# A change to a kernel

A Trainium2 kernel in Tile for eight cores. Each change is traced through the code before it is run; then its result is given, and at the end why.

## The inputs

From the reference program:

~~~python
kernel_name = 'mk_rec_standalone_d1_rec_r8_756f7b'
_drawn_inputs = setup_float32
def setup_float32(seed: int=0):
    np.random.seed(seed)
    _w = jnp.asarray
    def _rec_inputs():
        import jax
        import jax.numpy as jnp
        _rk = jax.random.key(0)
        r_x = -7.10856e-05 + 0.999911 * jax.random.normal(jax.random.fold_in(_rk, 1), (512, 512, 64), jnp.float32)
        return r_x
    r_x = _rec_inputs()
    def _L0_rec_setup():
        import jax, jax.numpy as jnp
        import numpy as np
        B, DIM, C = (256, 512, 64)
        INTER = DIM // 4
        EPS = 1e-05
        key = jax.random.key(0)
        ks = jax.random.split(key, 14)
        def n(k, shape, scale=0.05):
            return jax.random.normal(k, shape, dtype=jnp.float32) * scale
        return {'x': jax.random.normal(ks[0], (B, DIM, C), dtype=jnp.float32), 'W1': n(ks[1], (C, INTER, DIM)), 'b1': n(ks[2], (C, INTER)), 'g1': 1.0 + n(ks[3], (C, INTER)), 'be1': n(ks[4], (C, INTER)), 'm1': n(ks[5], (C, INTER)), 'v1': jax.random.uniform(ks[6], (C, INTER), dtype=jnp.float32, minval=0.5, maxval=1.5), 'W2': n(ks[7], (C, DIM, INTER)), 'b2': n(ks[8], (C, DIM)), 'g2': 1.0 + n(ks[9], (C, DIM)), 'be2': n(ks[10], (C, DIM)), 'm2': n(ks[11], (C, DIM)), 'v2': jax.random.uniform(ks[12], (C, DIM), dtype=jnp.float32, minval=0.5, maxval=1.5)}
    _L0_rec_all = _L0_rec_setup()
    _L0_rec_in = {k: v for k, v in _L0_rec_all.items() if k in ('W1', 'b1', 'g1', 'be1', 'm1', 'v1', 'W2', 'b2', 'g2', 'be2', 'm2', 'v2')}
    del _L0_rec_all
    return {'r_x': r_x, 'L0_rec_W1': _L0_rec_in['W1'], 'L0_rec_b1': _L0_rec_in['b1'], 'L0_rec_g1': _L0_rec_in['g1'], 'L0_rec_be1': _L0_rec_in['be1'], 'L0_rec_m1': _L0_rec_in['m1'], 'L0_rec_v1': _L0_rec_in['v1'], 'L0_rec_W2': _L0_rec_in['W2'], 'L0_rec_b2': _L0_rec_in['b2'], 'L0_rec_g2': _L0_rec_in['g2'], 'L0_rec_be2': _L0_rec_in['be2'], 'L0_rec_m2': _L0_rec_in['m2'], 'L0_rec_v2': _L0_rec_in['v2']}
def setup_float32(seed=0):
    import zlib
    import numpy as np
    out = dict(_drawn_inputs(seed))
    spreads = {}
    factors = {'L0_rec_b1': 5.659,
     'L0_rec_g1': 4.965,
     'L0_rec_be1': 5.899,
     'L0_rec_m1': 5.697,
     'L0_rec_g2': 200.0,
     'L0_rec_be2': 24.268,
     'L0_rec_v2': 21.836}
    for name, (base, spread) in spreads.items():
        noise = np.random.default_rng([zlib.crc32(name.encode()), seed]).standard_normal(out[name].shape)
        drawn = base * np.exp(spread * noise) if base else spread * noise
        out[name] = jnp.asarray(drawn.astype(out[name].dtype))
    for name, factor in factors.items():
        out[name] = (out[name] * factor).astype(out[name].dtype)
    return out
def setup_inputs():
    return {k: jnp.asarray(v).astype(jnp.bfloat16) for k, v in setup_float32(0).items()}
~~~

## The kernel

This version passes the check below.

~~~python
from contextlib import ExitStack
from concourse import bass, mybir
from concourse.kernels.custom_comms.operand import get_peer_info
from concourse.libnrt import ArmIdentity
from concourse.masks import make_identity
BF = mybir.dt.bfloat16
F32 = mybir.dt.float32
ACT = mybir.ActivationFunctionType
ALU = mybir.AluOpType
EPS = 1e-5
AXES = ("core_a", "core_b", "hbm")
def input_shard_spec():
    spec = {"r_x": (None, None, AXES)}
    for n in ("W1", "W2"):
        spec["L0_rec_" + n] = (AXES, None, None)
    for n in ("b1", "g1", "be1", "m1", "v1", "b2", "g2", "be2", "m2", "v2"):
        spec["L0_rec_" + n] = (AXES, None)
    return spec
def kernel(tc, ins, outs):
    nc = tc.nc
    ET = mybir.EngineType
    pid = nc.partition_id(engines=[ET.SP, ET.DVE])
    x = ins["r_x"]
    p = {k[len("L0_rec_"):]: v for k, v in ins.items() if k != "r_x"}
    out = outs[0]
    NC = 8
    NJ = 4
    NQ = 4
    NSLOT = 5
    NCH = NJ * NQ
    arms = [ArmIdentity(k, n=128) for k in range(128)]
    by_logical = {a.logical: a for a in arms}
    def credit_table():
        rows = []
        for a in arms:
            row, used = [], 0
            if a.logical % 8 == 0:
                for r in (4, 5, 6, 7, 1, 2, 3):
                    to = by_logical[a.logical + r]
                    free = get_peer_info(a.pa, to.pa).peer_dma_mask & ~used
                    bit = free & -free
                    used |= bit
                    row.append((int(to), bit.bit_length() - 1))
            rows.append(tuple(row))
        return tuple(rows)
    table = credit_table()
    with ExitStack() as es:
        const = es.enter_context(tc.tile_pool(name="const", bufs=1))
        raw = es.enter_context(tc.tile_pool(name="raw", bufs=4))
        work = es.enter_context(tc.tile_pool(name="work", bufs=2))
        ypool = es.enter_context(tc.tile_pool(name="ypool", bufs=5))
        opool = es.enter_context(tc.tile_pool(name="opool", bufs=3))
        tp = es.enter_context(tc.psum_pool(name="tp", bufs=3))
        hp = es.enter_context(tc.psum_pool(name="hp", bufs=2))
        yp = es.enter_context(tc.psum_pool(name="yp", bufs=3))
        recv = [const.tile([128, 7, 128, 8], BF, name=f"recv{s}") for s in range(NSLOT)]
        W1n = raw.tile([128, NC, 512], BF, name="W1n", tag="raw")
        xn = [raw.tile([128, 512, NC], BF, name="x0", tag="raw")]
        W2n = raw.tile([128, NQ, NC, 128], BF, name="W2n", tag="raw")
        prm = const.tile([40, 5, 128], BF, name="prm")
        ident = const.tile([128, 128], BF, name="ident")
        make_identity(nc, ident[:])
        w1v = p["W1"][:, :, :].rearrange("c i d -> i c d")
        w2v = p["W2"][:, :, :].rearrange("c (q d) i -> d q c i", d=128)
        def load_w1(c0):
            nc.sync.dma_start(out=W1n[:, c0:c0 + 2, :], in_=w1v[:, c0:c0 + 2, :])
        def load_w2(q):
            nc.sync.dma_start(out=W2n[:, q, :, :], in_=w2v[:, q, :, :])
        with tc.manual_schedule(engines={ET.SP, ET.Activation}):
            for n, nm in enumerate(("v", "g", "b", "m", "be")):
                nc.scalar.dma_start(out=prm[32:40, n, :], in_=p[nm + "1"][:, :])
                nc.gpsimd.dma_start(
                    out=prm[0:32, n, :], in_=p[nm + "2"][:, :].flatten().rearrange("(r e) -> r e", e=128)
                )
            nc.sync.dma_start(out=xn[0][:, 0:256, :], in_=x[0:128, 0:256, :])
            nc.sync.dma_start(out=xn[0][:, 256:512, :], in_=x[0:128, 256:512, :])
            load_w1(0)
            load_w1(2)
            load_w2(0)
            load_w1(4)
            load_w1(6)
            for q in range(1, NQ):
                load_w2(q)
        identf = const.tile([128, 128], F32, name="identf")
        sel = const.tile([32, NQ, 128], BF, name="sel")
        mask = const.tile([32, NC], BF, name="mask")
        selc = const.tile([32, NQ], BF, name="selc")
        epsc = const.tile([40, 1], F32, name="epsc")
        st = const.tile([40, 2, 128], F32, name="st")
        sq = const.tile([40, 128], F32, name="sq")
        tmp = const.tile([40, 128], F32, name="tmpf")
        rs = const.tile([40, 128], F32, name="rs")
        hilo = const.tile([32, 2, 128], BF, name="hilo")
        t2 = const.tile([32, 2, NC, 128], BF, name="t2")
        stT = const.tile([128, 2, 40], F32, name="stT")
        W1T = const.tile([128, NC, 4, 128], BF, name="W1T")
        W2T = const.tile([128, NQ, NC, 128], BF, name="W2T")
        warm = const.tile([128, 512], BF, name="warm")
        dmy = const.tile([40, 1], F32, name="dmy")
        def w1_pair(c0):
            t = tp.tile([128, 2, 4, 128], BF, name="w1t", tag="tp")
            for c in range(2):
                for k in range(4):
                    nc.tensor.transpose(t[:, c, k, :], W1n[:, c0 + c, k * 128:(k + 1) * 128], ident[:])
            nc.vector.tensor_copy(W1T[:, c0:c0 + 2, :, :], t[:])
        def w2_scale(q, eng):
            for c in range(NC):
                s = stT[:, 0, c * NQ + q:c * NQ + q + 1]
                eng.tensor_scalar_mul(W2n[:, q, c, :], W2n[:, q, c, :], s)
        def w2_turn(q):
            t = tp.tile([128, NC, 128], BF, name="w2t", tag="tp")
            for c in range(NC):
                nc.tensor.transpose(t[:, c, :], W2n[:, q, c, :], ident[:])
            nc.vector.tensor_copy(W2T[:, q, :, :], t[:])
        def x_part(j, xT, c0, k0, act=False):
            t = tp.tile([128, 4, 2, 128], BF, name="xt", tag="tp")
            for c in range(4):
                for k in range(2):
                    d = slice((k0 + k) * 128, (k0 + k + 1) * 128)
                    nc.tensor.transpose(t[:, c, k, :], xn[j][:, d, c0 + c], ident[:])
            if act:
                nc.scalar.copy(xT[:, :, k0:k0 + 2, :], t[:])
            else:
                nc.vector.tensor_copy(xT[:, :, k0:k0 + 2, :], t[:])
        def hidden_mm(xT, c0):
            ph = hp.tile([128, 2, 128], F32, name="ph", tag="h")
            for c in range(2):
                for k in range(4):
                    nc.tensor.matmul(
                        ph[:, c, :], W1T[:, c0 + c, k, :], xT[:, c0 % 4 + c, k, :], start=(k == 0), stop=(k == 3)
                    )
            return ph
        def hidden_act(ph, hT, c0):
            for c in range(2):
                cc = 32 + c0 + c
                nc.scalar.activation(
                    hT[:, c0 + c, :], ph[:, c, :], ACT.Relu,
                    bias=stT[:, 1, cc:cc + 1], scale=stT[:, 0, cc:cc + 1],
                )
        def second(hT, y, q):
            for c0 in (0, 4):
                py = yp.tile([128, 4, 128], F32, name="py", tag="y")
                for n in range(2):
                    nc.tensor.matmul(py[:], sel[:, q, :], t2[:, n, c0:c0 + 4, :], start=(n == 0), stop=False)
                for c in range(4):
                    nc.tensor.matmul(
                        py[:, c, :], hT[:, c0 + c, :], W2T[:, q, c0 + c, :], start=False, stop=(c == 3)
                    )
                d = slice(q % 2 * 128, q % 2 * 128 + 128)
                nc.scalar.activation(y[:, d, c0:c0 + 4].rearrange("p d c -> p c d"), py[:], ACT.Sigmoid)
        ys = {}
        def new_y(j, h):
            ys[j, h] = ypool.tile([128, 256, NC], BF, name="y", tag="y")
            return ys[j, h]
        cc = es.enter_context(
            tc.collective(
                replica_groups=[list(range(8))], shared_outs=[r[:] for r in recv], sems=NCH + 1 + NSLOT
            )
        )
        got, credits = cc.sems[:NCH + 1], cc.sems[NCH + 1:]
        def inc_total(arm, base):
            return sum(
                get_peer_info(by_logical[base + r].pa, arm.pa).peer_dma_mask.bit_count() for r in range(1, 8)
            )
        def send(k, d0, nd, sem):
            j, q = divmod(k, NQ)
            s = k % NSLOT
            for arm in tc.SwitchCoreId([ET.Pool], n=128):
                rank = arm.logical % 8
                base = arm.logical - rank
                if rank == 0:
                    if k == 0 and d0 == 0:
                        cc.wait_entry_barrier(synchronizes=[recv[0][:]])
                    if k >= NSLOT:
                        cc.wait_inc(credits[s], 1, block_collective=True)
                    cc.wait_inc(sem, inc_total(arm, base), acquire=[recv[s][:, :, d0:d0 + nd, :]])
                else:
                    if k >= NSLOT:
                        cc.wait_inc(credits[s], 1, acquire=[recv[s][:]], block_collective=True)
                    to = by_logical[base].pa
                    info = get_peer_info(arm.pa, to)
                    dy = q % 2 * 128 + d0
                    cc.remote_dma(
                        recv[s][:, rank - 1, d0:d0 + nd, :].rearrange("p d c -> p (d c)"),
                        ys[j, q // 2][:, dy:dy + nd, :].rearrange("p d c -> p (d c)"),
                        remote_sem=sem, pid=to.pnc, routing_id=to.rid,
                        dma_engine_mask=info.peer_dma_mask,
                    )
        def assemble(k, half):
            j, q = divmod(k, NQ)
            s = k % NSLOT
            with tc.If(pid == 0):
                d = slice(half * 64, half * 64 + 64)
                dy = q % 2 * 128 + half * 64
                o = opool.tile([128, 64, 64], BF, name="o", tag="o")
                nc.vector.tensor_copy(o[:, :, 0:8], ys[j, q // 2][:, dy:dy + 64, :])
                nc.vector.tensor_copy(
                    o[:, :, 8:64].rearrange("p d (r c) -> p r d c", c=8), recv[s][:, :, d, :]
                )
                d0 = q * 128 + half * 64
                nc.sync.dma_start(out=out[j * 128:(j + 1) * 128, d0:d0 + 64, :], in_=o[:])
        xT = [work.tile([128, 4, 4, 128], BF, name="xT", tag="xT") for _ in range(2)]
        hT = work.tile([128, NC, 128], BF, name="hT", tag="hT")
        y0 = new_y(0, 0)
        with tc.manual_schedule(engines={ET.PE, ET.DVE, ET.Activation}):
            nc.vector.memset(warm[:], 0.0)
            nc.vector.memset(epsc[:], EPS)
            nc.scalar.activation(dmy[:], epsc[:], ACT.Sqrt)
            nc.vector.tensor_copy(identf[:], ident[:])
            nc.vector.tensor_reduce(
                mask[:], ident[0:32, 0:32].rearrange("r (c q) -> r c q", q=NQ), axis=mybir.AxisListType.X, op=ALU.max
            )
            nc.vector.tensor_reduce(
                selc[:], ident[0:32, 0:32].rearrange("r (c q) -> r q c", q=NQ), axis=mybir.AxisListType.X, op=ALU.max
            )
            nc.vector.tensor_copy(sel[:], selc[:, :, None].to_broadcast([32, NQ, 128]))
            wp = yp.tile([128, 512], F32, name="wp", tag="y")
            for _ in range(9):
                nc.tensor.matmul(wp[:], warm[:, 0:128], warm[:], start=True, stop=True)
            x_part(0, xT[0], 0, 0)
            x_part(0, xT[1], 4, 0, act=True)
            nc.scalar.activation(sq[:], prm[:, 0, :], ACT.Sqrt, bias=epsc[:])
            nc.scalar.preload_act_table(ACT.Sigmoid)
            x_part(0, xT[0], 0, 2)
            x_part(0, xT[1], 4, 2, act=True)
            w1_pair(0)
            w1_pair(2)
            nc.vector.reciprocal(rs[:], sq[:])
            nc.vector.tensor_tensor(st[:, 0, :], rs[:], prm[:, 1, :], op=ALU.mult)
            nc.vector.tensor_tensor(tmp[:], prm[:, 2, :], prm[:, 3, :], op=ALU.subtract)
            nc.vector.tensor_tensor(tmp[:], tmp[:], st[:, 0, :], op=ALU.mult)
            nc.vector.tensor_tensor(st[:, 1, :], tmp[:], prm[:, 4, :], op=ALU.add)
            nc.vector.tensor_copy(hilo[:, 0, :], st[0:32, 1, :])
            nc.vector.tensor_tensor(hilo[:, 1, :], st[0:32, 1, :], hilo[:, 0, :], op=ALU.subtract)
            for n in range(2):
                nc.vector.tensor_tensor(
                    t2[:, n, :, :], hilo[:, n:n + 1, :].to_broadcast([32, NC, 128]),
                    mask[:, :, None].to_broadcast([32, NC, 128]), op=ALU.mult,
                )
            ph0 = hidden_mm(xT[0], 0)
            pst = yp.tile([128, 2, 40], F32, name="pst", tag="y")
            for n in range(2):
                nc.tensor.transpose(pst[:, n, :], st[:, n, :], identf[0:40, 0:40])
            nc.vector.tensor_copy(stT[:], pst[:])
            w2_scale(0, nc.gpsimd)
            hidden_act(ph0, hT, 0)
            hidden_act(hidden_mm(xT[0], 2), hT, 2)
            w1_pair(4)
            hidden_act(hidden_mm(xT[1], 4), hT, 4)
            w2_turn(0)
            w1_pair(6)
            hidden_act(hidden_mm(xT[1], 6), hT, 6)
            second(hT, y0, 0)
            for q in range(1, NQ):
                w2_scale(q, nc.vector)
                w2_turn(q)
                if q == 2:
                    y0 = new_y(0, 1)
                second(hT, y0, q)
        def load_x(j):
            t = raw.tile([128, 512, NC], BF, name=f"x{j}", tag="raw")
            nc.sync.dma_start(out=t[:], in_=x[j * 128:(j + 1) * 128, :, :])
            xn.append(t)
        for j in range(1, NJ):
            load_x(j)
        def block(j):
            hT = work.tile([128, NC, 128], BF, name="hT", tag="hT")
            for c0 in (0, 4):
                xT = work.tile([128, 4, 4, 128], BF, name="xT", tag="xT")
                x_part(j, xT, c0, 0)
                x_part(j, xT, c0, 2)
                for c in (c0, c0 + 2):
                    hidden_act(hidden_mm(xT, c), hT, c)
            for q in range(NQ):
                if q % 2 == 0:
                    y = new_y(j, q // 2)
                second(hT, y, q)
        send(0, 0, 64, got[NCH])
        send(0, 64, 64, got[0])
        for k in range(1, NQ):
            send(k, 0, 128, got[k])
        assemble(0, 0)
        assemble(0, 1)
        block(1)
        for k in range(1, NCH):
            if k >= NQ:
                send(k, 0, 128, got[k])
            if k + NSLOT - 1 < NCH:
                s = (k - 1) % NSLOT
                cc.remote_sem_update_broadcast(credits[s], signals=table, release=[recv[s][:]])
            assemble(k, 0)
            assemble(k, 1)
            if k == 3:
                block(2)
            if k == 7:
                block(3)
~~~

## The check

Each version is built for the chip and then run in the instruction-level simulator with its race detector on. The run must end, and the outputs must be finite and agree with the reference within bounds. A version can fail by a data race, a semaphore race, a deadlock, NaN or inf, wrong values, a read of memory that it has not written, or a refusal by the build. The simulator fills memory that was never written with NaN and refuses most reads of bytes that still belong to an earlier tile. Tile gives a tile its slot at its first write; tiles of one tag take their slots in the order in which the code first writes them, while other ready work may be reordered; a deadlock over slots is found when the kernel is built.

## Change 1, to the kernel above

~~~diff
--- before.py
+++ after.py
@@ -19,7 +19,8 @@
 def kernel(tc, ins, outs):
     nc = tc.nc
     ET = mybir.EngineType
-    pid = nc.partition_id(engines=[ET.SP, ET.DVE])
+    with tc.manual_schedule(engines={ET.SP, ET.DVE}):
+        pid = nc.partition_id(engines=[ET.SP, ET.DVE])
     x = ins["r_x"]
     p = {k[len("L0_rec_"):]: v for k, v in ins.items() if k != "r_x"}
     out = outs[0]
@@ -54,59 +55,64 @@
         hp = es.enter_context(tc.psum_pool(name="hp", bufs=2))
         yp = es.enter_context(tc.psum_pool(name="yp", bufs=3))
         recv = [const.tile([128, 7, 128, 8], BF, name=f"recv{s}") for s in range(NSLOT)]
+        xn = [raw.tile([128, 512, NC], BF, name="x0", tag="raw")]
         W1n = raw.tile([128, NC, 512], BF, name="W1n", tag="raw")
-        xn = [raw.tile([128, 512, NC], BF, name="x0", tag="raw")]
         W2n = raw.tile([128, NQ, NC, 128], BF, name="W2n", tag="raw")
         prm = const.tile([40, 5, 128], BF, name="prm")
         ident = const.tile([128, 128], BF, name="ident")
-        make_identity(nc, ident[:])
         w1v = p["W1"][:, :, :].rearrange("c i d -> i c d")
         w2v = p["W2"][:, :, :].rearrange("c (q d) i -> d q c i", d=128)
         def load_w1(c0):
             nc.sync.dma_start(out=W1n[:, c0:c0 + 2, :], in_=w1v[:, c0:c0 + 2, :])
         def load_w2(q):
             nc.sync.dma_start(out=W2n[:, q, :, :], in_=w2v[:, q, :, :])
-        with tc.manual_schedule(engines={ET.SP, ET.Activation}):
-            for n, nm in enumerate(("v", "g", "b", "m", "be")):
-                nc.scalar.dma_start(out=prm[32:40, n, :], in_=p[nm + "1"][:, :])
-                nc.gpsimd.dma_start(
+        def load_p(eng, nm, layer):
+            n = ("v", "g", "b", "m", "be").index(nm)
+            if layer == 1:
+                eng.dma_start(out=prm[32:40, n, :], in_=p[nm + "1"][:, :])
+            else:
+                eng.dma_start(
                     out=prm[0:32, n, :], in_=p[nm + "2"][:, :].flatten().rearrange("(r e) -> r e", e=128)
                 )
+        with tc.manual_schedule(engines={ET.SP, ET.Activation, ET.Pool}):
             nc.sync.dma_start(out=xn[0][:, 0:256, :], in_=x[0:128, 0:256, :])
+            for nm, layer in (("v", 2), ("v", 1), ("g", 2), ("b", 2), ("m", 2)):
+                load_p(nc.scalar, nm, layer)
+            make_identity(nc, ident[:])
+            for nm, layer in (("g", 1), ("b", 1), ("m", 1), ("be", 1), ("be", 2)):
+                load_p(nc.gpsimd, nm, layer)
             nc.sync.dma_start(out=xn[0][:, 256:512, :], in_=x[0:128, 256:512, :])
             load_w1(0)
             load_w1(2)
+            load_w1(4)
             load_w2(0)
-            load_w1(4)
             load_w1(6)
             for q in range(1, NQ):
                 load_w2(q)
         identf = const.tile([128, 128], F32, name="identf")
-        sel = const.tile([32, NQ, 128], BF, name="sel")
-        mask = const.tile([32, NC], BF, name="mask")
-        selc = const.tile([32, NQ], BF, name="selc")
-        epsc = const.tile([40, 1], F32, name="epsc")
+        sel = const.tile([64, NQ, 128], BF, name="sel")
+        mask = const.tile([64, NC], BF, name="mask")
+        selc = const.tile([64, NQ], BF, name="selc")
         st = const.tile([40, 2, 128], F32, name="st")
         sq = const.tile([40, 128], F32, name="sq")
         tmp = const.tile([40, 128], F32, name="tmpf")
-        rs = const.tile([40, 128], F32, name="rs")
-        hilo = const.tile([32, 2, 128], BF, name="hilo")
-        t2 = const.tile([32, 2, NC, 128], BF, name="t2")
+        hilo = const.tile([64, 128], BF, name="hilo")
+        t2 = const.tile([64, NC, 128], BF, name="t2")
         stT = const.tile([128, 2, 40], F32, name="stT")
         W1T = const.tile([128, NC, 4, 128], BF, name="W1T")
         W2T = const.tile([128, NQ, NC, 128], BF, name="W2T")
         warm = const.tile([128, 512], BF, name="warm")
-        dmy = const.tile([40, 1], F32, name="dmy")
         def w1_pair(c0):
             t = tp.tile([128, 2, 4, 128], BF, name="w1t", tag="tp")
             for c in range(2):
                 for k in range(4):
                     nc.tensor.transpose(t[:, c, k, :], W1n[:, c0 + c, k * 128:(k + 1) * 128], ident[:])
             nc.vector.tensor_copy(W1T[:, c0:c0 + 2, :, :], t[:])
-        def w2_scale(q, eng):
-            for c in range(NC):
-                s = stT[:, 0, c * NQ + q:c * NQ + q + 1]
-                eng.tensor_scalar_mul(W2n[:, q, c, :], W2n[:, q, c, :], s)
+        def w2_scale(q):
+            s = stT[:, 0, 0:32].rearrange("p (c q) -> p q c", q=NQ)[:, q, :]
+            nc.vector.tensor_tensor(
+                W2n[:, q, :, :], W2n[:, q, :, :], s[:, :, None].to_broadcast([128, NC, 128]), op=ALU.mult
+            )
         def w2_turn(q):
             t = tp.tile([128, NC, 128], BF, name="w2t", tag="tp")
             for c in range(NC):
@@ -140,8 +146,7 @@
         def second(hT, y, q):
             for c0 in (0, 4):
                 py = yp.tile([128, 4, 128], F32, name="py", tag="y")
-                for n in range(2):
-                    nc.tensor.matmul(py[:], sel[:, q, :], t2[:, n, c0:c0 + 4, :], start=(n == 0), stop=False)
+                nc.tensor.matmul(py[:], sel[:, q, :], t2[:, c0:c0 + 4, :], start=True, stop=False)
                 for c in range(4):
                     nc.tensor.matmul(
                         py[:, c, :], hT[:, c0 + c, :], W2T[:, q, c0 + c, :], start=False, stop=(c == 3)
@@ -204,55 +209,55 @@
         y0 = new_y(0, 0)
         with tc.manual_schedule(engines={ET.PE, ET.DVE, ET.Activation}):
             nc.vector.memset(warm[:], 0.0)
-            nc.vector.memset(epsc[:], EPS)
-            nc.scalar.activation(dmy[:], epsc[:], ACT.Sqrt)
+            nc.scalar.preload_act_table(ACT.Sigmoid)
             nc.vector.tensor_copy(identf[:], ident[:])
             nc.vector.tensor_reduce(
-                mask[:], ident[0:32, 0:32].rearrange("r (c q) -> r c q", q=NQ), axis=mybir.AxisListType.X, op=ALU.max
+                mask[:], ident[0:64, 0:64].rearrange("r (n c q) -> r c n q", n=2, q=NQ),
+                axis=mybir.AxisListType.XY, op=ALU.max,
             )
             nc.vector.tensor_reduce(
-                selc[:], ident[0:32, 0:32].rearrange("r (c q) -> r q c", q=NQ), axis=mybir.AxisListType.X, op=ALU.max
-            )
-            nc.vector.tensor_copy(sel[:], selc[:, :, None].to_broadcast([32, NQ, 128]))
+                selc[:], ident[0:64, 0:64].rearrange("r (c q) -> r q c", q=NQ),
+                axis=mybir.AxisListType.X, op=ALU.max,
+            )
+            nc.vector.tensor_copy(sel[:], selc[:, :, None].to_broadcast([64, NQ, 128]))
             wp = yp.tile([128, 512], F32, name="wp", tag="y")
-            for _ in range(9):
-                nc.tensor.matmul(wp[:], warm[:, 0:128], warm[:], start=True, stop=True)
+            def warm_up(n):
+                for _ in range(n):
+                    nc.tensor.matmul(wp[:], warm[:, 0:128], warm[:], start=True, stop=True)
+            warm_up(9)
             x_part(0, xT[0], 0, 0)
             x_part(0, xT[1], 4, 0, act=True)
-            nc.scalar.activation(sq[:], prm[:, 0, :], ACT.Sqrt, bias=epsc[:])
-            nc.scalar.preload_act_table(ACT.Sigmoid)
             x_part(0, xT[0], 0, 2)
-            x_part(0, xT[1], 4, 2, act=True)
+            x_part(0, xT[1], 4, 2)
             w1_pair(0)
-            w1_pair(2)
-            nc.vector.reciprocal(rs[:], sq[:])
-            nc.vector.tensor_tensor(st[:, 0, :], rs[:], prm[:, 1, :], op=ALU.mult)
+            nc.gpsimd.tensor_scalar(sq[:], prm[:, 0, :], EPS, -0.5, op0=ALU.add, op1=ALU.pow)
+            nc.vector.tensor_tensor(st[:, 0, :], sq[:], prm[:, 1, :], op=ALU.mult)
             nc.vector.tensor_tensor(tmp[:], prm[:, 2, :], prm[:, 3, :], op=ALU.subtract)
             nc.vector.tensor_tensor(tmp[:], tmp[:], st[:, 0, :], op=ALU.mult)
             nc.vector.tensor_tensor(st[:, 1, :], tmp[:], prm[:, 4, :], op=ALU.add)
-            nc.vector.tensor_copy(hilo[:, 0, :], st[0:32, 1, :])
-            nc.vector.tensor_tensor(hilo[:, 1, :], st[0:32, 1, :], hilo[:, 0, :], op=ALU.subtract)
-            for n in range(2):
-                nc.vector.tensor_tensor(
-                    t2[:, n, :, :], hilo[:, n:n + 1, :].to_broadcast([32, NC, 128]),
-                    mask[:, :, None].to_broadcast([32, NC, 128]), op=ALU.mult,
-                )
             ph0 = hidden_mm(xT[0], 0)
             pst = yp.tile([128, 2, 40], F32, name="pst", tag="y")
             for n in range(2):
                 nc.tensor.transpose(pst[:, n, :], st[:, n, :], identf[0:40, 0:40])
             nc.vector.tensor_copy(stT[:], pst[:])
-            w2_scale(0, nc.gpsimd)
             hidden_act(ph0, hT, 0)
+            w1_pair(2)
             hidden_act(hidden_mm(xT[0], 2), hT, 2)
+            w2_scale(0)
             w1_pair(4)
             hidden_act(hidden_mm(xT[1], 4), hT, 4)
             w2_turn(0)
+            nc.vector.tensor_copy(hilo[0:32, :], st[0:32, 1, :])
+            nc.vector.tensor_tensor(hilo[32:64, :], st[0:32, 1, :], hilo[0:32, :], op=ALU.subtract)
+            nc.gpsimd.tensor_tensor(
+                t2[:], hilo[:, None, :].to_broadcast([64, NC, 128]),
+                mask[:, :, None].to_broadcast([64, NC, 128]), op=ALU.mult,
+            )
             w1_pair(6)
             hidden_act(hidden_mm(xT[1], 6), hT, 6)
             second(hT, y0, 0)
             for q in range(1, NQ):
-                w2_scale(q, nc.vector)
+                w2_scale(q)
                 w2_turn(q)
                 if q == 2:
                     y0 = new_y(0, 1)
@@ -265,32 +270,37 @@
             load_x(j)
         def block(j):
             hT = work.tile([128, NC, 128], BF, name="hT", tag="hT")
-            for c0 in (0, 4):
-                xT = work.tile([128, 4, 4, 128], BF, name="xT", tag="xT")
-                x_part(j, xT, c0, 0)
-                x_part(j, xT, c0, 2)
-                for c in (c0, c0 + 2):
-                    hidden_act(hidden_mm(xT, c), hT, c)
+            y = None
+            for n in range(4):
+                c0 = n // 2 * 4
+                if n % 2 == 0:
+                    xT = work.tile([128, 4, 4, 128], BF, name="xT", tag="xT")
+                x_part(j, xT, c0, n % 2 * 2)
+                if n % 2 == 1:
+                    for c in (c0, c0 + 2):
+                        hidden_act(hidden_mm(xT, c), hT, c)
+                if n < 3:
+                    yield
             for q in range(NQ):
                 if q % 2 == 0:
                     y = new_y(j, q // 2)
                 second(hT, y, q)
+            yield
         send(0, 0, 64, got[NCH])
         send(0, 64, 64, got[0])
         for k in range(1, NQ):
             send(k, 0, 128, got[k])
-        assemble(0, 0)
-        assemble(0, 1)
-        block(1)
-        for k in range(1, NCH):
-            if k >= NQ:
-                send(k, 0, 128, got[k])
-            if k + NSLOT - 1 < NCH:
-                s = (k - 1) % NSLOT
-                cc.remote_sem_update_broadcast(credits[s], signals=table, release=[recv[s][:]])
-            assemble(k, 0)
-            assemble(k, 1)
-            if k == 3:
-                block(2)
-            if k == 7:
-                block(3)
+        with tc.manual_schedule(engines={ET.PE, ET.DVE, ET.Activation, ET.SP}):
+            for k in range(NCH):
+                j = k // NQ
+                if k % NQ == 0 and j + 1 < NJ:
+                    steps = block(j + 1)
+                if k >= NQ:
+                    send(k, 0, 128, got[k])
+                if 1 <= k < NCH - NSLOT + 1:
+                    s = (k - 1) % NSLOT
+                    cc.remote_sem_update_broadcast(credits[s], signals=table, release=[recv[s][:]])
+                assemble(k, 0)
+                assemble(k, 1)
+                if j + 1 < NJ:
+                    next(steps)
~~~

### Trace

1. Hunks in order.
 - `partition_id` goes inside `manual_schedule` for SP and DVE.
 - `x0` is declared before `W1n`. Parameter loads are split over ACT and Pool, Pool becomes manual, and `load_w1(4)` moves before `load_w2(0)`.
 - `sel`, `mask`, `selc`, `hilo` and `t2` go to 64 partitions. `epsc`, `rs` and `dmy` disappear.
 - `w2_scale` becomes one broadcast multiply. `second` uses one matmul of depth 64.
 - The Sqrt activation becomes a Pool `tensor_scalar` with `pow`. `hilo` and `t2` are built later, `t2` on Pool. `w1_pair(2)` moves down.
 - `block` becomes a generator stepped after each `assemble`, in a manual section over PE, DVE, ACT and SP.

2. Parameter coverage: are all ten pieces of `prm` written? ACT loads v2, v1, g2, b2, m2. Pool loads g1, b1, m1, be1, be2. The index `("v", "g", "b", "m", "be").index(nm)` matches the reads of `prm[:, 0, :]` to `prm[:, 4, :]`. Rows 0:32 and 32:40 are written for all five, so no byte of `prm` stays NaN.

3. Raw slots: the tag has four. First writes are now `x0`, `W1n`, `W2n`, x1; x2 then takes the slot of `x0`, and x3 that of `W1n`. Only the first compute section reads those two, and it waits for neither x2 nor x3, so no slot cycle forms. The order of `load_w1(4)` and `load_w2(0)` touches different bytes.

4. Selection masks. `ident[0:64, 0:64]` split as `(n c q)` with n=2, q=4 gives c=8. The max over n and q leaves `mask[r, c]` = 1 where (r mod 32)//4 = c, shape [64, 8]. `selc` has c=16 and leaves 1 where r mod 4 = q. For r=37, r mod 32 = 5: c=1, q=1, the same as r=5. High and low rows therefore carry the same selection.

5. Does the depth-64 matmul equal the old two? `t2[r, c, :] = hilo[r, :] * mask[r, c]`, and `sel[r, q, :]` picks r mod 4 = q. For q=1, c=1 the rows r=5 and r=37 contribute hi + lo. Operands start at partition 0 with 64 rows. The output is 4*128 fp32 = 2048 bytes, one bank, and `start=True` covers all of it; the later `start=False` matmuls then add. The sum is the old one.

6. `hilo[32:64, :]` is written from `st[0:32, 1, :]` and `hilo[0:32, :]`. Is the partition shift legal? Both SBUF inputs start in quadrant 0, so the Trainium skill's VectorE page on two inputs in different quadrants does not describe a hang here; its model treats inputs and output separately, and 32 is a quadrant start. The preceding copy fills `hilo[0:32]`. The Pool product reads all 64 rows at the same partitions it writes, and everything is in SBUF.

7. Pool `tensor_scalar`: `(v + EPS) ** -0.5` from bf16 `prm` into fp32 `sq`, 40 rows. Both are SBUF, which suits an engine without a PSUM port. The variance is positive (at least 0.5 for layer 1, and 21.8 times that for layer 2), so no NaN arises. `st[:, 0, :] = sq * g` then equals the old reciprocal of a square root times g. Whether Pool takes `pow` as a scalar op is not stated by the Trainium skill; this remains a modest build risk.

8. `w2_scale`: `stT[:, 0, 0:32]` viewed as `p (c q) -> p q c`, then q, gives column c*4+q, the column the old scalar used. The broadcast shape is [128, 8, 128], equal to `W2n[:, q, :, :]`. The in-place pattern is identical on input and output. Mixed bf16 and fp32 operands are accepted elsewhere, as in the `st` product.

9. Order in the first manual section, by hand. PE: three `tp` tiles, the fourth after DVE copies the first, then `w1_pair(0)`, then `ph0`, then the `pst` transposes. DVE copies `x_part` results and W1T, then forms `st`, waiting on Pool. Pool's `tensor_scalar` needs only ACT's v loads, and nothing from DVE. Next DVE copies `stT` and ACT drains `ph0`. `hidden_mm(xT[1], 4)` needs the first `hp` slot, already drained. `w2_turn(0)` follows `w2_scale(0)`. `hilo` precedes `t2`, and `t2` precedes `second`. Can a send sit before `t2` on Pool? `send(0, ...)` reads `ys[0, 0]`, which depends on `t2`, so it cannot. In `yp`, `wp`, `pst` and the first `py` fill three slots; `wp` has no reader and frees after its matmuls.

10. The generator's count. At k=0, 1, 2 `next` ends at the yields for n=0, 1, 2. At k=3, n=3 does not yield; the four `second` calls run and the last `yield` is met. Four calls, four yields, no StopIteration. At k=4 and k=8 a new generator starts; at k=12 `j + 1 < NJ` is false and none is stepped. `y` is reset on q=0 and 2. `hT` and `xT` each alternate over two slots, and readers of the older tile come earlier in PE order.

11. Is y present before it is sent? Block 1 finishes at k=3; `send(4)` is traced at k=4. Block 3 finishes at k=11, before `send(12)`. With `ypool` at five, `y(2,1)` is the sixth tile and takes the slot of `y(0,0)` at k=7, long after sends and assembles 0 and 1. `y(3,1)` takes that of `y(1,0)` at k=11, after k=4 and 5.

12. Credits. The old test `k + NSLOT - 1 < NCH` means k<12; the new one is 1<=k<12. Eleven broadcasts release recv for sends 5 to 15, with `s = (k - 1) % NSLOT`: k=1 gives slot 0 for send 5, k=11 gives slot 0 for send 15. Each carries `release=[recv[s][:]]` after both halves of `assemble(k-1)`, so a remote write cannot meet an unread slot.

13. Can the new DVE order make a cycle across cores? On rank 0, `assemble(k)` waits for `got[k]`, hence for the peers' `send(k)`. That needs the broadcast at k-4, which needs `assemble(k-5)`. Peers' block steps wait on their own Pool sends, with the same backward credits. Could Pool place `send(8)` before the broadcast of k=4? `send(8)` reads `ys[2, 0]`, written at k=7 behind `assemble(7)` on DVE through `x_part`, so the older broadcast is ready far earlier. Sends 5 to 7 use only broadcasts 1 to 3, ready once assembles 0 to 2 are done, and their y follows `assemble(2)` on DVE. No cycle appears.

14. SP in manual order: each output DMA waits for its DVE copies; `load_x` is traced before and depends on nothing later. Three `o` slots are released by those DMAs. `tc.If(pid == 0)` uses only DVE and SP, both holding `pid`.

15. Weighing. No certain fault was found. The riskiest new access is the remote reuse of `recv` under interleaved blocks, closed by `release=[recv[s][:]]` after `assemble(k-1)`. The remaining doubt lies in builder acceptance of Pool `pow` and of `tc.If` in a manual section. The forecast is a pass.

Verdict before the run: it passes the check (chance of passing: 81 in 100).

### Result

The version was refused by the build.

~~~text
AssertionError: tensor_scalar on nc.gpsimd: op0=add and op1=pow must each be one of bypass, add, subtract, mult, max, min, is_equal, is_gt, is_ge, is_le, is_lt, the Pool engine's TENSOR_SCALAR op set (neuron-cc: NCC_IXCG966 "Instruction engine check failed (Pool)"; a bit-vector op pair is a Vector-engine-only form there, NCC_IBIR766). not_equal and the bit-vector ops run on nc.vector.tensor_scalar; divide, pow, mod and abs_max on neither engine's tensor_scalar
~~~

## Trying a fix

The message refuses the pair `op0=add`, `op1=pow` of a `tensor_scalar` on `nc.gpsimd`. `add` is in the listed set and `pow` is not; the last line excludes `pow` on both engines' `tensor_scalar`, so moving the call to `nc.vector` is no cure. The change set this off with `nc.gpsimd.tensor_scalar(sq[:], prm[:, 0, :], EPS, -0.5, ...)`, the only `pow` printed; step 7 left it as a doubt. A repair must supply 1/sqrt(v + EPS) on all 40 rows before `st[:, 0, :]`. The Sqrt activation with bias `epsc`, then the vector `reciprocal`, did so in the passing version. The Sigmoid preload has to follow that Sqrt, so it moves there. The rest of the change stays.

~~~diff
--- before.py
+++ after.py
@@ -94,4 +94,6 @@
         mask = const.tile([64, NC], BF, name="mask")
         selc = const.tile([64, NQ], BF, name="selc")
+        epsc = const.tile([40, 1], F32, name="epsc")
+        rs = const.tile([40, 128], F32, name="rs")
         st = const.tile([40, 2, 128], F32, name="st")
         sq = const.tile([40, 128], F32, name="sq")
@@ -210,5 +212,5 @@
         with tc.manual_schedule(engines={ET.PE, ET.DVE, ET.Activation}):
             nc.vector.memset(warm[:], 0.0)
-            nc.scalar.preload_act_table(ACT.Sigmoid)
+            nc.vector.memset(epsc[:], EPS)
             nc.vector.tensor_copy(identf[:], ident[:])
             nc.vector.tensor_reduce(
@@ -231,6 +233,8 @@
             x_part(0, xT[1], 4, 2)
             w1_pair(0)
-            nc.gpsimd.tensor_scalar(sq[:], prm[:, 0, :], EPS, -0.5, op0=ALU.add, op1=ALU.pow)
-            nc.vector.tensor_tensor(st[:, 0, :], sq[:], prm[:, 1, :], op=ALU.mult)
+            nc.scalar.activation(sq[:], prm[:, 0, :], ACT.Sqrt, bias=epsc[:])
+            nc.scalar.preload_act_table(ACT.Sigmoid)
+            nc.vector.reciprocal(rs[:], sq[:])
+            nc.vector.tensor_tensor(st[:, 0, :], rs[:], prm[:, 1, :], op=ALU.mult)
             nc.vector.tensor_tensor(tmp[:], prm[:, 2, :], prm[:, 3, :], op=ALU.subtract)
             nc.vector.tensor_tensor(tmp[:], tmp[:], st[:, 0, :], op=ALU.mult)
~~~

No `pow` remains. ACT runs Sqrt after its one early copy and before `hidden_act`; it needs only `prm` and the `epsc` memset, which comes early on DVE, so no cycle forms. `rs` and `epsc` add 516 bytes of fp32 per partition, and the earlier kernel held both. The main risk is a fault hidden by the early refusal, such as the XY reduction or `tc.If` inside the manual section. A pass is the likelier result. Chance of passing: 80 in 100.

The patched version passed the check.

The run confirms that the patch cures the fault for the check; the patched version was not run on a chip. It gives up the reciprocal square root on Pool and the preload at the start of the section; ACT has a Sqrt again. "The Sigmoid preload has to follow that Sqrt" is false as a condition of correctness: by the Trainium skill's ScalarE page, the back end places a table load before every activation that needs one. Pool could still do the `add`, with Sqrt on its result and no `epsc`; this was not tried.

## Why change 1 failed

The rule that decides the case comes from the build's message: both ops of a Pool `tensor_scalar` have to be in that instruction's own set. Before the change the square root was an ACT activation and the reciprocal a `nc.vector.reciprocal`, so no `tensor_scalar` had to form a power.

On a chip. The build refuses this version, so no program exists and nothing reaches a chip.

The trace in hindsight. Step 7 reached the refused line, checked memory and sign of the operand, and left `pow` as "a modest build risk". Step 15 repeated the doubt and still forecast a pass. The forecast thus rested on Pool's `tensor_scalar` taking `pow`, which the message shows to be false.

The printed code held a warning: the kernel before the change has no `pow` anywhere. That shows no precedent, though not the rule; the op list itself stands in the message. Every run of the program depended on this one line being accepted, so the open question deserved more weight than a chance of 81 left it.

Steps 9, 11 and 14 hold where they decide the order: `wp` and `pst` fill slots before the first `py`, `y(2,1)` takes the slot of `y(0,0)`, and `load_x` depends on nothing later. The patched version keeps all three and passes, the 64-row selection and the stepped blocks with them.

To carry over. When a change moves arithmetic to another engine or fuses it into one instruction, check each ALU op against the set that this instruction accepts on that engine. An op name found nowhere in the passing kernel is unproven there until such a rule is found.
